# A change to a kernel

A Trainium2 kernel in raw Bass. Each change is traced through the code before it is run; then its result is given, and at the end why.

## The inputs

From the reference program:

~~~python
kernel_name = 'mk_gnn_preln_d1_gnn_r32_3dbe6e'
~~~

The reference program's inputs, by name, type and shape:

~~~text
x: float32 [625, 768]
src: int32 [20000]
dst: int32 [20000]
L0_gnn_W1s: float32 [768, 768]
L0_gnn_b1s: float32 [768]
L0_gnn_W1d: float32 [768, 768]
L0_gnn_b1d: float32 [768]
L0_gnn_attn1: float32 [8, 96]
L0_gnn_ln1_w: float32 [768]
L0_gnn_ln1_b: float32 [768]
L0_gnn_Wos: float32 [768, 768]
L0_gnn_bos: float32 [768]
L0_gnn_Wod: float32 [768, 768]
L0_gnn_bod: float32 [768]
L0_gnn_attno: float32 [1, 768]
L0_gnn_lno_w: float32 [768]
L0_gnn_lno_b: float32 [768]
~~~

## The kernel

This version passes the check below. Parts that the changes do not touch are left out, as marked.

~~~python
import concourse.bass as bass
from concourse import mybir
from contextlib import ExitStack
def gnn_kernel(nc, x, src, dst, W1s, b1s, W1d, b1d, attn1, ln1_w, ln1_b,
               Wos, bos, Wod, bod, attno, lno_w, lno_b, out):
    f32, bf16, i32 = mybir.dt.float32, mybir.dt.bfloat16, mybir.dt.int32
    ALU, ACT, AX = mybir.AluOpType, mybir.ActivationFunctionType, mybir.AxisListType
    ds = bass.ds
    P = 128
    N, D = x.shape
    E = src.shape[0]
    NC = -(-N // P)
    NLAST = N - (NC - 1) * P
    KC = D // P
    H1 = attn1.shape[0]
    G = 4
    QT = -(-((E + (G - 1) * N) // G) // P)
    ROW = D + 8
    HALF = ROW // 2
    EP = 125
    ET = E // EP
    assert EP * ET == E and N <= NC * P and QT * P * G >= E
    LO = 32
    HI = NC * P // LO
    NEG = -1.0e30
    EPS = 1e-5
    RING = 3
    LOOPS = QT // RING
    SIX = 2 * RING
    ITEMS = QT + NC - 1
    src_sorted = nc.dram_tensor("src_sorted", [E + ET, 1], i32).ap()
    src_win = nc.dram_tensor("src_win", [E + 1, G], i32).ap()
    fs_table = [nc.dram_tensor(f"fs_table{l}", [NC * P, ROW], f32).ap() for l in range(2)]
    fd_table = [nc.dram_tensor(f"fd_table{l}", [NC * P, ROW], f32).ap() for l in range(2)]
    h_saved = nc.dram_tensor("h_saved", [P, NC * D], f32).ap()
    ctx = ExitStack()
    with ctx:
        def sb(name, shape, dt=f32):
            return ctx.enter_context(nc.sbuf_tensor(name, shape, dt))
        def sem(name):
            return ctx.enter_context(nc.semaphore(name))
        vres = sb("vres", [P, QT, ROW])
        gring = sb("gring", [P, RING, G, ROW])
        fring = sb("fring", [P, RING, ROW])
# ... lines 45 to 48 left out
        srcq = sb("srcq", [P, QT, G], i32)
        dstrow = sb("dstrow", [P, QT], i32)
        dstq = sb("dstq", [P, QT])
        ident = sb("ident", [P, P])
        slotidx = sb("slotidx", [P, RING, G + 1], i32)
# ... lines 54 to 66 left out
        ps = ctx.enter_context(nc.psum_tensor("ps", [P, 8, 512], f32))
# ... lines 68 to 73 left out
            def __init__(self, flat):
                self.flat, self.at = flat, 0
# ... lines 76 to 92 left out
        xt = cv([NC, D])
# ... lines 94 to 100 left out
        lnw, lnb = lnwb[:, 0:D], lnwb[:, D:2 * D]
        stats = cv([NC, 12])
        mv = cv([NC, 2])
        rstd = cv([NC])
        shift = cv([NC])
# ... lines 106 to 111 left out
        oh_hi = cv([ET, HI], bf16)
# ... lines 113 to 120 left out
        digitf = ch([2, ET])
# ... lines 122 to 141 left out
        first = cz([2, NC])
# ... lines 143 to 157 left out
        iota_lo = cz([P])
# ... lines 159 to 172 left out
            v["sm"] = cg([QT, 2])
            v["back"] = cg([2, H])
            v["w"] = cg([QT, H])
            v["iota"] = cg([P])
            v["hot"] = cg([RING, P])
            v["zrow"] = cg([512], bf16)
            return v
        wts = gflat[:, 0:2 * KC * D].rearrange("p (m k n) -> p m k n", m=2, k=KC)
        edges_in = sem("edges_in")
        x_in = sem("x_in")
        pad_ready = sem("pad_ready")
        params_in = [sem(f"params_in{l}") for l in range(2)]
        attn_in = sem("attn_in")
        ln_in = sem("ln_in")
        weights_in = [[sem(f"weights_in{l}_{m}") for m in range(2)] for l in range(2)]
        consts_ready = sem("consts_ready")
        pool_step = sem("pool_step")
        dve_step = sem("dve_step")
        act_step = sem("act_step")
        digits_ready = sem("digits_ready")
# ... lines 193 to 210 left out
        var_ready = sem("var_ready")
        sd_ready = sem("sd_ready")
        h_ready = [sem(f"h_ready{l}") for l in range(2)]
        norm_ready = sem("norm_ready")
# ... lines 215 to 218 left out
        proj_read = sem("proj_read")
        tbl_ready = sem("tbl_ready")
        tbl_stored = [sem(f"tbl_stored{k}") for k in range(4)]
        prep_done = sem("prep_done")
        idx_ready = [sem(f"idx_ready{l}") for l in range(2)]
        rows_in_a = [[sem(f"rows_in_a{l}_{r}") for r in range(RING)] for l in range(2)]
        rows_in_b = [[sem(f"rows_in_b{l}_{r}") for r in range(RING)] for l in range(2)]
# ... lines 226 to 231 left out
        sum_mm = [sem(f"sum_mm{l}") for l in range(2)]
# ... lines 233 to 240 left out
        w_mm = sem("w_mm")
        w_ready = sem("w_ready")
        wT_ready = sem("wT_ready")
        comb_const = sem("comb_const")
        hot_ready = [sem(f"hot_ready{l}") for l in range(2)]
        item_mm = [sem(f"item_mm{l}") for l in range(2)]
        mean_ready = sem("mean_ready")
        elu_exp = sem("elu_exp")
        kept_in = sem("kept_in")
        y_ready = sem("y_ready")
        y_stored = sem("y_stored")
        heads = (H1, 1)
        ACT_EDGES = (G - 1, G)
        PER = (12, 10)
        params = ((W1s, b1s, W1d, b1d, attn1, ln1_w, ln1_b), (Wos, bos, Wod, bod, attno, lno_w, lno_b))
        class Link:
            def __init__(self, eng, s):
                self.eng, self.s, self.n = eng, s, 0
            def __call__(self, ins):
                self.need(self.note(ins))
            def note(self, ins):
                self.n += 1
                ins.then_inc(self.s, 1)
                return self.n
            def need(self, count):
                self.eng.wait_ge(self.s, count)
        def bc(ap, axis, n):
            v = ap.unsqueeze(axis)
            shape = list(v.shape)
            shape[axis] = n
            return v.to_broadcast(shape)
        def stored_target(l, k):
            per_layer = len([n for n in range(2 * NC) if n % 4 == k])
            return 16 * per_layer * (l + 1)
        def kept(c):
            return fflat[:, c * D:(c + 1) * D] if c < RING else zflat[:, (c - RING) * D:(c - RING + 1) * D]
        def gmx(l):
            return gmax[:, :, :] if l == 0 else gmax[:, :, :].rearrange("p t h -> p (t h)")[:, 0:QT].unsqueeze(2)
        block = ctx.enter_context(nc.Block())
        @block.sync
        def _(sp):
            sp.dma_start(dst_e[0:EP, :], dst.rearrange("(p t) -> p t", t=ET)).then_inc(edges_in, 16)
            sp.wait_ge(consts_ready, 1)
            sp.dma_start(dst_n[0:EP - 1, :], dst[1:1 + (EP - 1) * ET].rearrange("(p t) -> p t", t=ET))\
                .then_inc(edges_in, 16)
            sp.dma_start(dst_n[EP - 1:EP, 0:ET - 1], dst[1 + (EP - 1) * ET:E].rearrange("(a t) -> a t", a=1))\
                .then_inc(edges_in, 16)
            sp.dma_start(src_e[0:EP, :], src.rearrange("(p t) -> p t", t=ET)).then_inc(edges_in, 16)
            sp.dma_start(xt[:, 0:NC - 1, :], x[0:(NC - 1) * P, :].rearrange("(c p) d -> p c d", p=P))\
                .then_inc(x_in, 16)
            sp.wait_ge(pad_ready, 1)
            sp.dma_start(xt[0:NLAST, NC - 1, :], x[(NC - 1) * P:N, :]).then_inc(x_in, 16)
            def load_biases(l):
                for to, of in ((bias[:, 0, :], params[l][1]), (bias[:, 1, :], params[l][3])):
                    sp.dma_start(to, of.partition_broadcast(P)).then_inc(params_in[l], 16)
            def load_attention(l):
                sp.dma_start(a08[:, :], params[l][4].rearrange("h d -> (h d)").partition_broadcast(P))\
                    .then_inc(attn_in, 16)
            def load_weights(l, which=(0, 1)):
                for m in which:
                    sp.dma_start(wts[:, m, :, :], params[l][2 * m].rearrange("(k p) n -> p k n", p=P))\
                        .then_inc(weights_in[l][m], 16)
            load_weights(0, (0,))
            load_biases(0)
            load_attention(0)
            load_weights(0, (1,))
            sp.wait_ge(edges_in, 64)
            sp.dma_start(src_sorted[0:E, :].rearrange("(p t) a -> p (t a)", t=ET), src_e[0:EP, :])\
                .then_inc(src_copied, 16)
            sp.dma_start(src_sorted[E:E + ET, :].rearrange("(a t) o -> a (t o)", a=1), srcwin[0:1, 0:ET])\
                .then_inc(src_copied, 16)
            sp.wait_ge(order_known, 1)
            sp.dma_start(srcwin[0:EP, 0:ET], src_sorted[0:E, :].rearrange("(p t) a -> p (t a)", t=ET))\
# ... lines 314 to 323 left out
            for l in range(2):
                for n in range(2 * NC):
                    c, m = n // 2, n % 2
                    to = (fs_table, fd_table)[m][l]
                    sp.wait_ge(tbl_ready, 2 * NC * l + n + 1)
                    sp.dma_start(to[c * P:(c + 1) * P, :], tbl[:, n % 4, :]).then_inc(tbl_stored[n % 4], 16)
                sp.wait_ge(dlt_ready[l], QT)
                if l == 0:
                    load_attention(1)
                    sp.wait_ge(h_stored, 16)
                    sp.dma_start(fflat[:, 0:RING * D], h_saved[:, 0:RING * D]).then_inc(kept_in, 16)
                    sp.dma_start(zflat[:, 0:(NC - RING) * D], h_saved[:, RING * D:NC * D]).then_inc(kept_in, 16)
                else:
                    sp.dma_start(fflat[:, 0:RING * D].rearrange("p (c d) -> p c d", c=RING),
                                 x[0:RING * P, :].rearrange("(c p) d -> p c d", p=P)).then_inc(kept_in, 16)
                    for c in range(RING, NC):
                        k = P if c < NC - 1 else NLAST
                        sp.dma_start(kept(c)[0:k, :], x[c * P:c * P + k, :]).then_inc(kept_in, 16)
                sp.wait_ge(item_mm[l], ITEMS)
                sp.dma_start(lnw, params[l][5].partition_broadcast(P)).then_inc(ln_in, 16)
                sp.dma_start(lnb, params[l][6].partition_broadcast(P)).then_inc(ln_in, 16)
                if l == 0:
                    load_weights(1)
                    load_biases(1)
            for c in range(NC):
                k = P if c < NC - 1 else NLAST
                sp.wait_ge(y_ready, c + 1)
                sp.dma_start(out[c * P:c * P + k, :], xt[0:k, c, :]).then_inc(y_stored, 16)
            sp.wait_ge(y_stored, 16 * NC)
        @block.gpsimd
        def _(po):
            step = Link(po, pool_step)
            def take_wait(k=0):
                return nc.gpsimd.tensor_tensor(turn[:, k + 1:k + 2], turn[:, 0:1], turn[:, 0:1], ALU.add)
            step(nc.gpsimd.memset(turn[:, :], 0))
            step(nc.gpsimd.memset(dst_n[96:P, :], 1 << 20))
            nc.gpsimd.memset(srcwin[:, :], 0).then_inc(consts_ready, 1)
            step(nc.gpsimd.memset(ident[:, :], 0.0))
            step(nc.gpsimd.affine_select(out=ident[:, :], in_=ident[:, :], compare_op=ALU.not_equal, fill=1.0,
# ... lines 363 to 375 left out
            step(nc.gpsimd.iota(qidx, pattern=[[P, QT]], base=0, channel_multiplier=1,
                                allow_small_or_imprecise_dtypes=True))
            nc.gpsimd.memset(zeroQ, 0.0).then_inc(consts_ready, 1)
            po.wait_ge(src_copied, 32)
            po.wait_ge(flag_ready, 1)
            not_sorted = po.value_load(flag[0:1, 0:1])
            with po.If(not_sorted > 0):
                with po.Fori(0, ET) as i:
                    po.wait_ge(pos_ready, i + 1)
                    take_wait().then_inc(turn_done, 1)
                    po.indirect_dma_start(src_sorted, bass.IndirectOffsetOnAxis(ap=pos_i[0:EP, :], axis=0),
                                          src_c[0:EP, :], None).then_inc(scattered, 16)
                    po.wait_ge(turn_done, i + 1)
                po.wait_ge(scattered, 16 * ET)
                po.sem_inc(order_known, 1)
            with po.Else():
                po.sem_inc(order_known, 1)
            po.wait_ge(win_stored, 32)
            po.wait_ge(e0_ready, 1)
            for t in range(QT):
                po.indirect_dma_start(srcq[:, t, :], None, src_win,
                                      bass.IndirectOffsetOnAxis(ap=e0i[:, t:t + 1], axis=0)).then_inc(srcq_in, 16)
            po.wait_ge(srcq_in, 16 * QT)
            def gathers(l, t, u, trip, first):
                if first:
                    for k in range(4):
                        po.wait_ge(tbl_stored[k], stored_target(l, k))
                nc.gpsimd.tensor_copy(slotidx[:, u, 0:G],
                                      srcq[:, ds(t, 1), :].rearrange("p a g -> p (a g)"))\
                    .then_inc(idx_ready[l], 1)
                nc.gpsimd.tensor_copy(slotidx[:, u, G:G + 1], dstrow[:, ds(t, 1)]).then_inc(idx_ready[l], 1)
                po.wait_ge(idx_ready[l], t * 2 + 2)
                if not first:
                    po.wait_ge(sum_mm[l], (t - RING) * G + 2)
                take_wait()
                po.indirect_dma_start(fring[:, u, :], None, fd_table[l],
                                      bass.IndirectOffsetOnAxis(ap=slotidx[:, u, G:G + 1], axis=0))\
                    .then_inc(rows_in_a[l][u], 16)
                for j in range(G):
                    if j == 2 and not first:
                        po.wait_ge(sum_mm[l], (t - RING + 1) * G)
                        take_wait(1)
                    po.indirect_dma_start(gring[:, u, j, :], None, fs_table[l],
                                          bass.IndirectOffsetOnAxis(ap=slotidx[:, u, j:j + 1], axis=0))\
                        .then_inc((rows_in_a, rows_in_b)[j // 2][l][u], 16)
            def linear(l, t, u, trip):
                H = heads[l]
                po.wait_ge(rows_in_a[l][u], (trip + 1) * 48)
                po.wait_ge(rows_in_b[l][u], (trip + 1) * 32)
                nc.gpsimd.tensor_tensor(lin[:, u, :, 0:H], gring[:, u, :, D:D + H],
                                        bc(fring[:, u, D:D + H], 1, G), ALU.add).then_inc(lin_step[l], 1)
                po.wait_ge(lin_step[l], t + 1)
                po.wait_ge(prep_done, 1)
                mk = mask[:, ds(t, 1), :].rearrange("p a g -> p (a g)")
                nc.gpsimd.tensor_tensor(lin[:, u, :, 0:H], lin[:, u, :, 0:H],
                                        bc(mk, 2, H), ALU.add).then_inc(lin_ready[l], 1)
            def weigh3(t, u):
                po.wait_ge(exp_done[0], t + 1)
                row = gring[:, u, G - 1, 0:D].rearrange("p (h d) -> p h d", h=H1)
                nc.gpsimd.tensor_tensor(row, row, bc(gring[:, u, G - 1, D:D + H1], 2, D // H1), ALU.mult)\
                    .then_inc(prod3_ready, 1)
            for l in range(2):
                gathers(l, 0, 0, 0, True)
                gathers(l, 1, 1, 0, True)
                linear(l, 0, 0, 0)
                gathers(l, 2, 2, 0, True)
                if l == 0:
                    weigh3(0, 0)
                linear(l, 1, 1, 0)
                with po.Fori(1, LOOPS) as i:
                    for u in range(RING):
                        gathers(l, i * RING + u, u, i, False)
                        if l == 0:
                            weigh3(i * RING + (u - 2), (u - 2) % RING)
                        prev = (u - 1) % RING
                        linear(l, i * RING + (u - 1), prev, i if u else i - 1)
                for t in range(LOOPS * RING, QT):
                    gathers(l, t, t % RING, t // RING, False)
                    if l == 0:
                        weigh3(t - 2, (t - 2) % RING)
                    linear(l, t - 1, (t - 1) % RING, (t - 1) // RING)
                linear(l, QT - 1, (QT - 1) % RING, (QT - 1) // RING)
                if l == 0:
                    weigh3(QT - 2, (QT - 2) % RING)
                    weigh3(QT - 1, (QT - 1) % RING)
                cb = combine_views(heads[l])
                po.wait_ge(sum_mm[l], (QT - 1) * G)
                nc.gpsimd.memset(cb["zrow"][0:1, :], 0.0).then_inc(comb_const, 1)
                nc.gpsimd.iota(cb["iota"], pattern=[[1, P]], base=0, channel_multiplier=0,
                               allow_small_or_imprecise_dtypes=True).then_inc(comb_const, 1)
        @block.scalar
        def _(act):
            step = Link(act, act_step)
            def sqrt_var(n, of):
                act.wait_ge(var_ready, n)
                nc.scalar.activation(of, of, ACT.Sqrt).then_inc(sd_ready, 1)
            def copy_hT(l, c):
                act.wait_ge(hT_mm, NC * l + c + 1)
                b = 2 * (c % 2)
                nc.scalar.activation(hT[:, :, c * P:(c + 1) * P],
                                     psf[:, b * 512:b * 512 + D].rearrange("p (k n) -> p k n", k=KC),
                                     ACT.Copy).then_inc(hT_ready, 1)
            def weigh(l, t, u):
                H = heads[l]
                act.wait_ge(dlt_ready[l], t + 1)
                if l == 0:
                    nc.scalar.activation(gring[:, u, :, D:D + H], dlt[:, u, :, 0:H], ACT.Exp).then_inc(exp_done[l], 1)
                    act.wait_ge(exp_done[l], t + 1)
                    for j in range(ACT_EDGES[l]):
                        for h in range(H):
# ... lines 486 to 489 left out
                else:
                    nc.scalar.activation(dlt[:, u, :, 0:1], dlt[:, u, :, 0:1], ACT.Exp).then_inc(exp_done[l], 1)
                    act.wait_ge(exp_done[l], t + 1)
                    for j in range(G):
                        nc.scalar.activation(gring[:, u, j, :], gring[:, u, j, :], ACT.Copy,
                                             scale=dlt[:, u, j, 0:1]).then_inc(prod_ready[l], 1)
            def save(l, t, u):
                act.wait_ge(sum_mm[l], (t + 1) * G)
                b = 2 * u
                row = vres[:, ds(t, 1), :].rearrange("p a n -> p (a n)")
                nc.scalar.activation(row[:, 0:HALF], ps[:, b, 0:HALF], ACT.Copy)
                nc.scalar.activation(row[:, HALF:ROW], ps[:, b + 1, 0:HALF], ACT.Copy).then_inc(sum_saved[l], 1)
            sqrt_var(1, rstd)
            act.wait_ge(norm_ready, 1)
            for c in range(NC):
                nc.scalar.activation(ht[:, c, :], xt[:, c, :], ACT.Relu, bias=shift[:, c:c + 1],
                                     scale=rstd[:, c:c + 1]).then_inc(h_ready[0], 1)
            for c in range(NC):
                copy_hT(0, c)
            for l in range(2):
                for k in range(4):
                    act.wait_ge(tbl_stored[k], stored_target(l, k))
                weigh(l, 0, 0)
                for t in range(1, RING):
                    weigh(l, t, t)
                    save(l, t - 1, t - 1)
                with act.Fori(1, LOOPS) as i:
# ... lines 517 to 522 left out
                save(l, QT - 1, (QT - 1) % RING)
                cb = combine_views(heads[l])
                act.wait_ge(w_arg, l + 1)
                nc.scalar.activation(cb["mT"][0:QT, :, :], cb["mT"][0:QT, :, :], ACT.Exp).then_inc(wT_ready, 1)
                for c in range(NC):
                    act.wait_ge(mean_ready, NC * l + c + 1)
                    step(nc.scalar.activation(expneg[:, c, :], xt[:, c, :], ACT.Relu, scale=-1.0))
                    nc.scalar.activation(expneg[:, c, :], expneg[:, c, :], ACT.Exp, scale=-1.0).then_inc(elu_exp, 1)
                for c in range(NC):
                    sqrt_var(NC * l + c + 2, rstd[:, c:c + 1])
                    if l == 0 and c:
                        copy_hT(1, c - 1)
                if l == 0:
                    copy_hT(1, NC - 1)
        @block.vector
        def _(ve):
            step = Link(ve, dve_step)
            tt, ts = nc.vector.tensor_tensor, nc.vector.tensor_scalar
            def pick(to, of, less):
                part = picked[:, :]
                step(nc.vector.memset(to[:, :], 0.0))
                for c in range(NC):
                    step(ts(part, chunkof[:, c:c + QT], float(c), None, ALU.is_equal))
                    if less:
                        step(nc.vector.scalar_tensor_tensor(part, of, -less * c, part, ALU.add, ALU.mult))
                    else:
                        step(tt(part, of, part, ALU.mult))
                    step(tt(to[:, c:c + QT], to[:, c:c + QT], part, ALU.add))
            def var_of(c):
                for k in range(2):
                    got = step.note(nc.vector.bn_stats(stats[:, c, 6 * k:6 * k + 6],
                                                       xt[:, c, k * (D // 2):(k + 1) * (D // 2)]))
                return got
            nc.vector.memset(xt[96:P, NC - 1, :], 0.0).then_inc(pad_ready, 1)
            step(nc.vector.memset(zero8, 0.0))
            def table_consts(l):
                ve.wait_ge(attn_in, 16 * (l + 1))
                step(ts(a02, a08[:, :], 0.2, None, ALU.mult))
                step(ts(a08[:, :], a08[:, :], 0.8, None, ALU.mult))
                for k in range(4):
                    step(nc.vector.memset(tbl[:, k, D:ROW], 1.0))
            def table(l, n):
                H = heads[l]
                m, k = n % 2, n % 4
                ve.wait_ge(params_in[l], 32)
                if n >= 4:
                    ve.wait_ge(tbl_stored[k], stored_target(l, k) - 16 * (len(range(n, 2 * NC, 4))))
                ve.wait_ge(proj_mm, 2 * NC * l + n + 1)
                b = 4 + 2 * (n % 2)
                for hf in range(2):
                    last = tt(tbl[:, k, hf * (D // 2):(hf + 1) * (D // 2)], ps[:, b + hf, 0:D // 2],
                              bias[:, m, hf * (D // 2):(hf + 1) * (D // 2)], ALU.add)
                    if hf == 0:
                        step.note(last)
                last.then_inc(proj_read, 1)
                ve.wait_ge(proj_read, 2 * NC * l + n + 1)
                step(tt(tmp, tbl[:, k, 0:D], a02, ALU.mult))
                nc.vector.reduce_sum(tbl[:, k, D:D + H], tmp.rearrange("p (h d) -> p h d", h=H),
                                     axis=AX.X).then_inc(tbl_ready, 1)
                ve.wait_ge(tbl_ready, 2 * NC * l + n + 1)
            ve.wait_ge(edges_in, 64)
            ve.wait_ge(consts_ready, 2)
            step(tt(unsorted_e[0:EP, :], dst_e[0:EP, :], dst_n[0:EP, :], ALU.is_gt))
            step(nc.vector.reduce_sum(nodecnt[0:EP, :], unsorted_e[0:EP, :], axis=AX.X))
            step(ts(digit[0:EP, 0, :], dst_e[0:EP, :], LO - 1, None, ALU.bitwise_and))
            step(ts(digit[0:EP, 1, :], dst_e[0:EP, :], LO.bit_length() - 1, None, ALU.logical_shift_right))
            step(nc.vector.tensor_copy(digitf[0:EP, :, :], digit[0:EP, :, :]))
            tt(oh_lo[0:EP, :, :], bc(iota_lo[0:EP, 0:LO], 1, ET), bc(digitf[0:EP, 0, :], 2, LO),
               ALU.is_equal).then_inc(digits_ready, 1)
            ve.wait_ge(x_in, 32)
            for c in range(NC):
                step.need(var_of(c))
                step(nc.vector.bn_aggr(mv[:, c, :], stats[:, c, :]))
            ts(rstd.unsqueeze(2), mv[:, :, 1:2], EPS, None, ALU.add).then_inc(var_ready, 1)
            ve.wait_ge(sd_ready, 1)
            step(nc.vector.reciprocal(rstd, rstd))
            nc.vector.scalar_tensor_tensor(shift, mv[:, :, 0], -1.0, rstd, ALU.mult, ALU.mult).then_inc(norm_ready, 1)
            tt(oh_hi[0:EP, :, :], bc(iota_lo[0:EP, 0:HI], 1, ET), bc(digitf[0:EP, 1, :], 2, HI),
               ALU.is_equal).then_inc(digits_ready, 1)
            table_consts(0)
            table(0, 0)
            ve.wait_ge(hist_done, 1)
            nc.vector.tensor_copy(flag[0:1, :], ps[0:1, 1, 0:1]).then_inc(flag_ready, 1)
            nc.vector.tensor_copy(cnt32[0:LO, :], ps[0:LO, 0, 0:HI]).then_inc(prep_in, 1)
            ve.wait_ge(hist_done, 2)
            step(nc.vector.tensor_copy(cnt[:, 0, :], ps[:, 2, 0:NC]))
            step(ts(cnt_i, cnt[:, 0, :], float(G - 1), None, ALU.add))
            step(ts(cnt_i, cnt_i, G.bit_length() - 1, None, ALU.logical_shift_right))
# ... lines 611 to 623 left out
            with ve.If(not_sorted > 0):
                for c in range(NC):
                    ts(rank[:, c, :], ident[:, :], first[:, 0, c:c + 1], None, ALU.mult).then_inc(base_in, 1)
                ve.wait_ge(base_mm, 1)
                nc.vector.tensor_copy(base.rearrange("p a b -> p (a b)"), psf[:, 0:NC * P])\
                    .then_inc(base_in, 1)
                with ve.Fori(0, ET) as i:
# ... lines 631 to 633 left out
                    tt(jd, oh_lo[0:EP, ds(i, 1), :].to_broadcast([EP, HI, LO]),
                       bc(oh_hi[0:EP, ds(i, 1), :].rearrange("p a c -> p (a c)"), 2, LO), ALU.mult).then_inc(joint_ready, 1)
                    ve.wait_ge(joint_mm, i + 1)
                    flat = lambda v: v[0:EP, :, :].rearrange("p a b -> p (a b)")
                    tt(flat(rank), psf[0:EP, 0:NC * P], flat(base), ALU.add).then_inc(base_in, 1)
                    ve.wait_ge(base_in, NC + 2 + i * 7)
                    tt(flat(rank), flat(rank), flat(joint), ALU.mult).then_inc(base_in, 1)
                    ve.wait_ge(base_in, NC + 3 + i * 7)
                    nc.vector.reduce_sum(pos_f[0:EP, :], flat(rank), axis=AX.X).then_inc(base_in, 1)
                    ve.wait_ge(base_in, NC + 4 + i * 7)
                    nc.vector.tensor_copy(pos_i[0:EP, :], pos_f[0:EP, :]).then_inc(base_in, 1)
# ... lines 645 to 664 left out
            step(tt(wB[:, :, 2, :], ohB[:, 0:NC, :], bc(cnt[:, 1, :], 2, QT), ALU.mult))
            tt(wB2, ohB[:, NC:2 * NC, :], bc(cnt[:, 0, :], 2, QT), ALU.mult).then_inc(prep_in, 1)
            ve.wait_ge(win_in, 32)
            for j in range(G):
# ... lines 669 to 684 left out
            step(tt(left, q[:, 3, :], e0, ALU.subtract))
            ts(e0i, e0, float(E), None, ALU.min).then_inc(e0_ready, 1)
            table(0, 1)
            step(tt(mask[:, :, :], bc(iota4, 1, QT), bc(left, 2, G), ALU.is_ge))
# ... lines 689 to 701 left out
            def logits(l, t, u, trip, first=False):
                H = heads[l]
# ... lines 704 to 706 left out
                def mark(ins):
                    k[0] += 1
                    ins.then_inc(loop_step[l], 1)
                    return k[0]
                def need(count):
                    ve.wait_ge(loop_step[l], base + count)
                def add(j):
                    return mark(tt(z[:, j % 2, :], gring[:, u, j, 0:D], fring[:, u, 0:D], ALU.add))
                def weigh(j):
                    kw = dict(accum_out=redu[:, j, 0:1]) if l else {}
                    if j < G - 1 or l:
                        return mark(nc.vector.scalar_tensor_tensor(z[:, j % 2, :], z[:, j % 2, :], 0.0, a08[:, :],
                                                                   ALU.max, ALU.mult, **kw))
                    halves = lambda v: v.rearrange("p (h n) -> p h n", h=2)
                    ve.wait_ge(z_added, t + 1)
                    nc.vector.scalar_tensor_tensor(halves(z[:, j % 2, :]), ps[:, 6:8, 0:D // 2], 0.0, halves(a08[:, :]),
                                                   ALU.max, ALU.mult, **kw).then_inc(z_used, 1)
                def total(j):
                    return mark(nc.vector.tensor_reduce(redu[:, j, :], z[:, j % 2, :].rearrange("p (h d) -> p h d", h=H),
                                                        axis=AX.X, op=ALU.add))
                ago = not first
                tl, ul = t - 1, (u - 1) % RING
                def logit():
                    ve.wait_ge(lin_ready[l], tl + 1)
                    return mark(tt(lgt[:, :, 0:H], redu[:, :, 0:H], lin[:, ul, :, 0:H], ALU.add))
                def largest():
                    return mark(nc.vector.tensor_reduce(mnow[:, 0:H], lgt[:, :, 0:H].rearrange("p g h -> p h g"),
                                                        axis=AX.X, op=ALU.max))
# ... lines 735 to 766 left out
                else:
                    ve.wait_ge(rows_in_b[l][u], (trip + 1) * 32)
                    need(b1)
                    a3 = add(3)
# ... lines 771 to 777 left out
            def finish(l, t, u):
                H = heads[l]
                tt(dlt[:, u, :, 0:H], lgt[:, :, 0:H], bc(mnow[:, 0:H], 1, G), ALU.subtract).then_inc(dlt_ready[l], 1)
                nc.vector.tensor_copy(gmx(l)[:, ds(t, 1), :].rearrange("p a h -> p (a h)"), mnow[:, 0:H])\
                    .then_inc(gmax_saved[l], 1)
            def segments(l):
                H = heads[l]
                cb = combine_views(H)
                T = QT
# ... lines 787 to 790 left out
                step(nc.vector.tensor_copy(dq, ps[0:T, 2, 0:P]))
                ve.wait_ge(sum_mm[l], (QT - 2) * G)
                step(nc.vector.memset(brk[0:T, :], 1.0))
                step(tt(b3[:, :, 1:P], bc(dq[:, 1:P], 1, H), bc(dq[:, 0:P - 1], 1, H), ALU.not_equal))
# ... lines 795 to 798 left out
                step(nc.vector.tensor_tensor_scan(fl(cb["fwd"]), brk[0:T, 0:H * P], fl(cb["mT"]), NEG, ALU.add, ALU.max))
                ve.wait_ge(sum_mm[l], (QT - 1) * G)
                step(nc.vector.tensor_tensor_scan(fl(cb["seg"])[:, ::-1], brk[0:T, 1:H * P + 1][:, ::-1],
                                                  fl(cb["fwd"])[:, ::-1], NEG, ALU.add, ALU.max))
# ... lines 803 to 833 left out
            def hot(l, i, u, first, scale_tile):
                H = heads[l]
# ... lines 836 to 852 left out
            def nodes(l):
                H = heads[l]
# ... lines 855 to 859 left out
                for c in range(NC):
                    pc = psf[:, c * D:(c + 1) * D].rearrange("p (h d) -> p h d", h=H)
                    tt(xt[:, c, :].rearrange("p (h d) -> p h d", h=H), pc, bc(dn[:, c, :], 2, D // H), ALU.mult)\
                        .then_inc(mean_ready, 1)
                ve.wait_ge(kept_in, (32, 32 + 16 * (1 + NC - RING))[l])
                for c in range(NC + 1):
                    b = c - 1
                    if c < NC:
                        v = xt[:, c, :]
                        ve.wait_ge(mean_ready, NC * l + c + 1)
                        ve.wait_ge(elu_exp, NC * l + c + 1)
                        now = step.note(nc.vector.scalar_tensor_tensor(v, v, 0.0, expneg[:, c, :], ALU.max, ALU.add))
                    if c:
                        w = xt[:, b, :]
                        ve.wait_ge(sd_ready, NC * l + b + 2)
                        ago = step.note(nc.vector.reciprocal(rstd[:, b:c], rstd[:, b:c]))
                    if c < NC:
                        step.need(now)
                        if l == 0:
                            now = step.note(nc.vector.scalar_tensor_tensor(v, v, -1.0, kept(c), ALU.add, ALU.add))
                        else:
                            now = step.note(ts(v, v, -1.0, None, ALU.add))
                    if c:
                        step.need(ago)
# ... lines 884 to 887 left out
                    if c:
                        ve.wait_ge(ln_in, 32 * (l + 1))
                        step.need(ago)
                        ago = step.note(tt(w, w, lnw, ALU.mult))
                    if c < NC:
                        step.need(now)
                        now = step.note(nc.vector.bn_aggr(mv[:, c, :], stats[:, c, :]))
                    if c:
                        step.need(ago)
                        if l == 0:
                            tt(ht[:, b, :], w, lnb, ALU.add).then_inc(h_ready[1], 1)
                        else:
                            ago = step.note(tt(w, w, lnb, ALU.add))
                    if c < NC:
                        step.need(now)
                        ts(rstd[:, c:c + 1], mv[:, c, 1:2], EPS, None, ALU.add).then_inc(var_ready, 1)
                    if c and l:
                        step.need(ago)
                        tt(w, w, kept(b), ALU.add).then_inc(y_ready, 1)
                    if l == 0 and c == NC - 2:
                        table_consts(1)
                        table(1, 0)
            for l in range(2):
                for n in range(1 if l else 2, 2 * NC):
                    table(l, n)
                for t in range(RING):
                    logits(l, t, t, 0, t == 0)
                with ve.Fori(1, LOOPS) as i:
                    for u in range(RING):
                        logits(l, i * RING + u, u, i)
                for t in range(LOOPS * RING, QT):
                    logits(l, t, t % RING, t // RING)
                H, u, n = heads[l], (QT - 1) % RING, QT * PER[l] - 2
# ... lines 921 to 924 left out
                nc.vector.tensor_reduce(mnow[:, 0:H], lgt[:, :, 0:H].rearrange("p g h -> p h g"),
                                        axis=AX.X, op=ALU.max).then_inc(loop_step[l], 1)
                ve.wait_ge(loop_step[l], n + 2)
                finish(l, QT - 1, u)
# ... lines 929 to 938 left out
        def _(te):
            mm = nc.tensor.matmul
            def transposes(l, c):
                te.wait_ge(h_ready[l], c + 1)
                if c >= 2:
                    te.wait_ge(hT_ready, NC * l + c - 1)
                for k in range(KC):
                    b = 2 * (c % 2) * 512 + k * P
                    last = nc.tensor.transpose(psf[:, b:b + P], ht[:, c, k * P:(k + 1) * P], ident[:, :])
                last.then_inc(hT_mm, 1)
# ... lines 949 to 965 left out
            te.wait_ge(hT_ready, 2)
            te.wait_ge(digits_ready, 2)
            for k in range(ET):
                mm(ps[0:LO, 0, 0:HI], oh_lo[0:EP, k, :], oh_hi[0:EP, k, :], start=(k == 0), stop=(k == ET - 1))
            mm(ps[:, 1, 0:1], ones[0:EP, :], nodecnt[0:EP, :], start=True, stop=True).then_inc(hist_done, 1)
            te.wait_ge(prep_in, 1)
            for r in range(P // LO):
# ... lines 973 to 977 left out
            mm(ps[:, 1, 0:2 * NC], ones, c2, start=True, stop=True)
            mm(ps[:, 3, 0:2 * NC], tri_strict, c2, start=True, stop=True).then_inc(prep_mm, 1)
            te.wait_ge(flag_ready, 1)
            not_sorted = te.value_load(flag[0:1, 0:1])
# ... lines 982 to 1006 left out
            mm(ps[:, 2, 0:4 * QT], ones, fi, start=True, stop=True)
            mm(ps[:, 3, 0:4 * QT], tri_incl, fi, start=True, stop=True).then_inc(prep_mm, 1)
            project(0, 2)
            te.wait_ge(e0_ready, 1)
            transposes(0, 2)
            def add_rows(l, t, u, trip, first):
                if l:
                    return
                te.wait_ge(rows_in_a[l][u], (trip + 1) * 48)
                te.wait_ge(rows_in_b[l][u], (trip + 1) * 32)
                if not first:
                    te.wait_ge(z_used, t)
                for hf in range(2):
                    at = slice(hf * (D // 2), (hf + 1) * (D // 2))
                    mm(ps[:, 6 + hf, 0:D // 2], ident[:, :], gring[:, u, G - 1, at], start=True, stop=False)
                    last = mm(ps[:, 6 + hf, 0:D // 2], ident[:, :], fring[:, u, at], start=False, stop=True)
                last.then_inc(z_added, 1)
            def sums(l, t, u, first):
                if not first:
                    te.wait_ge(sum_saved[l], t - (RING - 1))
                for j in range(G):
                    if j < ACT_EDGES[l]:
                        te.wait_ge(prod_ready[l], t * ACT_EDGES[l] + (j + 1))
                    else:
                        te.wait_ge(prod3_ready, t + 1)
                    for hf in range(2):
                        last = mm(ps[:, 2 * u + hf, 0:HALF], ident[:, :], gring[:, u, j, hf * HALF:(hf + 1) * HALF],
                                  start=(j == 0), stop=(j == G - 1), skip_group_check=True)
                    last.then_inc(sum_mm[l], 1)
            def item_trip(l, i0, n):
                why = "the items are made on the chip within these bounds"
                _, where = nc.values_load_multi_w_load_instructions(
                    items[0:1, ds(i0, n), :].rearrange("p i k -> p (i k)"), engines=(mybir.EngineType.PE,),
                    min_val=0, max_val=QT - 1, skip_runtime_bounds_check_because=why)
                for u in range(n):
                    C = nc.s_assert_within(where[2 * u + 1], 0, NC - 1, skip_runtime_bounds_check_because=why)
                    item(l, i0 + u, u % RING, where[2 * u], C)
            def item(l, i, u, T, C):
                cb = combine_views(heads[l])
                te.wait_ge(hot_ready[l], i + 1)
                te.wait_ge(comb_const, 2 * l + 2)
                row = vres[:, ds(T, 1), :].rearrange("p a n -> p (a n)")
                third = D // 3
                for k in range(3):
                    mm(psf[:, ds(C * D + k * third, third)], cb["hot"][:, u, :], row[:, k * third:(k + 1) * third],
                       start=False, stop=False, skip_group_check=True)
                dn = row[:, D:ROW] if l == 0 else row[:, D + 1:D + 2]
                mm(psf[:, ds(C * 8 + NC * D, dn.shape[1])], cb["hot"][:, u, :], dn,
                   start=False, stop=False, skip_group_check=True).then_inc(item_mm[l], 1)
            for l in range(2):
                H = heads[l]
# ... lines 1058 to 1094 left out
                def clear(b):
                    mm(ps[:, b, :], cb["zrow"][0:1, 0:P], cb["zrow"][0:1, :], start=True, stop=False,
                       skip_group_check=True)
# ... lines 1098 to 1109 left out
_INS = ['x', 'src', 'dst', 'L0_gnn_W1s', 'L0_gnn_b1s', 'L0_gnn_W1d', 'L0_gnn_b1d', 'L0_gnn_attn1', 'L0_gnn_ln1_w',
        'L0_gnn_ln1_b', 'L0_gnn_Wos', 'L0_gnn_bos', 'L0_gnn_Wod', 'L0_gnn_bod', 'L0_gnn_attno', 'L0_gnn_lno_w',
        'L0_gnn_lno_b']
def kernel(**inputs):
# ... lines 1114 to 1119 left out
    for name in _INS:
        a = _np.ascontiguousarray(inputs[name])
        arrays[f"in_{name}_dram"] = a
        args.append(nc.dram_tensor(f"in_{name}_dram", a.shape, _mybir.dt.from_np(a.dtype), kind="ExternalInput").ap())
    out = nc.dram_tensor("out_0_dram", inputs['x'].shape, _mybir.dt.float32, kind="ExternalOutput").ap()
# ... lines 1125 to 1128 left out
~~~

## The check

Each version is built for the chip and then run in the instruction-level simulator with its race detector on. The run must end, and the outputs must be finite and agree with the reference within bounds. A version can fail by a data race, a semaphore race, a deadlock, NaN or inf, wrong values, a read of memory that it has not written, or a refusal by the build. The simulator fills memory that was never written with NaN and refuses most reads of bytes that still belong to an earlier tile.

## Change 1, to the kernel above

~~~diff
--- before.py
+++ after.py
@@ -179,7 +179,7 @@
             return v
         wts = gflat[:, 0:2 * KC * D].rearrange("p (m k n) -> p m k n", m=2, k=KC)
         edges_in = sem("edges_in")
-        x_in = sem("x_in")
+        x_in = [sem(f"x_in{k}") for k in range(3)]
         pad_ready = sem("pad_ready")
         params_in = [sem(f"params_in{l}") for l in range(2)]
         attn_in = sem("attn_in")
@@ -247,6 +247,7 @@
         mean_ready = sem("mean_ready")
         elu_exp = sem("elu_exp")
         kept_in = sem("kept_in")
+        kept_biased = sem("kept_biased")
         y_ready = sem("y_ready")
         y_stored = sem("y_stored")
         heads = (H1, 1)
@@ -286,10 +287,7 @@
             sp.dma_start(dst_n[EP - 1:EP, 0:ET - 1], dst[1 + (EP - 1) * ET:E].rearrange("(a t) -> a t", a=1))\
                 .then_inc(edges_in, 16)
             sp.dma_start(src_e[0:EP, :], src.rearrange("(p t) -> p t", t=ET)).then_inc(edges_in, 16)
-            sp.dma_start(xt[:, 0:NC - 1, :], x[0:(NC - 1) * P, :].rearrange("(c p) d -> p c d", p=P))\
-                .then_inc(x_in, 16)
-            sp.wait_ge(pad_ready, 1)
-            sp.dma_start(xt[0:NLAST, NC - 1, :], x[(NC - 1) * P:N, :]).then_inc(x_in, 16)
+            sp.dma_start(xt[:, 0, :], x[0:P, :]).then_inc(x_in[0], 16)
             def load_biases(l):
                 for to, of in ((bias[:, 0, :], params[l][1]), (bias[:, 1, :], params[l][3])):
                     sp.dma_start(to, of.partition_broadcast(P)).then_inc(params_in[l], 16)
@@ -301,6 +299,10 @@
                     sp.dma_start(wts[:, m, :, :], params[l][2 * m].rearrange("(k p) n -> p k n", p=P))\
                         .then_inc(weights_in[l][m], 16)
             load_weights(0, (0,))
+            sp.dma_start(xt[:, 1:NC - 1, :], x[P:(NC - 1) * P, :].rearrange("(c p) d -> p c d", p=P))\
+                .then_inc(x_in[1], 16)
+            sp.wait_ge(pad_ready, 1)
+            sp.dma_start(xt[0:NLAST, NC - 1, :], x[(NC - 1) * P:N, :]).then_inc(x_in[2], 16)
             load_biases(0)
             load_attention(0)
             load_weights(0, (1,))
@@ -396,23 +398,47 @@
                 po.indirect_dma_start(srcq[:, t, :], None, src_win,
                                       bass.IndirectOffsetOnAxis(ap=e0i[:, t:t + 1], axis=0)).then_inc(srcq_in, 16)
             po.wait_ge(srcq_in, 16 * QT)
-            def gathers(l, t, u, trip, first):
-                if first:
-                    for k in range(4):
-                        po.wait_ge(tbl_stored[k], stored_target(l, k))
+            def first_gathers(l):
+                assert G * ROW <= KC * D
+                for t in range(RING):
+                    nc.gpsimd.tensor_copy(slotidx[:, t, 0:G], srcq[:, t, :]).then_inc(idx_ready[l], 1)
+                    nc.gpsimd.tensor_copy(slotidx[:, t, G:G + 1], dstrow[:, t:t + 1]).then_inc(idx_ready[l], 1)
+                for k in (0, 2):
+                    po.wait_ge(tbl_stored[k], stored_target(l, k))
+                po.wait_ge(idx_ready[l], 2 * RING)
+                take_wait()
+                def sources(t):
+                    for j in range(G):
+                        po.indirect_dma_start(gring[:, t, j, :], None, fs_table[l],
+                                              bass.IndirectOffsetOnAxis(ap=slotidx[:, t, j:j + 1], axis=0))\
+                            .then_inc((rows_in_a, rows_in_b)[j // 2][l][t], 16)
+                def destinations(t):
+                    po.indirect_dma_start(fring[:, t, :], None, fd_table[l],
+                                          bass.IndirectOffsetOnAxis(ap=slotidx[:, t, G:G + 1], axis=0))\
+                        .then_inc(rows_in_a[l][t], 16)
+                sources(0)
+                for k in (1, 3):
+                    po.wait_ge(tbl_stored[k], stored_target(l, k))
+                take_wait(1)
+                destinations(0)
+                destinations(1)
+                sources(1)
+                linear(l, 0, 0, 0)
+                destinations(2)
+                sources(2)
+            def gathers(l, t, u, trip):
                 nc.gpsimd.tensor_copy(slotidx[:, u, 0:G],
                                       srcq[:, ds(t, 1), :].rearrange("p a g -> p (a g)"))\
                     .then_inc(idx_ready[l], 1)
                 nc.gpsimd.tensor_copy(slotidx[:, u, G:G + 1], dstrow[:, ds(t, 1)]).then_inc(idx_ready[l], 1)
                 po.wait_ge(idx_ready[l], t * 2 + 2)
-                if not first:
-                    po.wait_ge(sum_mm[l], (t - RING) * G + 2)
+                po.wait_ge(sum_mm[l], (t - RING) * G + 2)
                 take_wait()
                 po.indirect_dma_start(fring[:, u, :], None, fd_table[l],
                                       bass.IndirectOffsetOnAxis(ap=slotidx[:, u, G:G + 1], axis=0))\
                     .then_inc(rows_in_a[l][u], 16)
                 for j in range(G):
-                    if j == 2 and not first:
+                    if j == 2:
                         po.wait_ge(sum_mm[l], (t - RING + 1) * G)
                         take_wait(1)
                     po.indirect_dma_start(gring[:, u, j, :], None, fs_table[l],
@@ -435,22 +461,19 @@
                 nc.gpsimd.tensor_tensor(row, row, bc(gring[:, u, G - 1, D:D + H1], 2, D // H1), ALU.mult)\
                     .then_inc(prod3_ready, 1)
             for l in range(2):
-                gathers(l, 0, 0, 0, True)
-                gathers(l, 1, 1, 0, True)
-                linear(l, 0, 0, 0)
-                gathers(l, 2, 2, 0, True)
+                first_gathers(l)
                 if l == 0:
                     weigh3(0, 0)
                 linear(l, 1, 1, 0)
                 with po.Fori(1, LOOPS) as i:
                     for u in range(RING):
-                        gathers(l, i * RING + u, u, i, False)
+                        gathers(l, i * RING + u, u, i)
                         if l == 0:
                             weigh3(i * RING + (u - 2), (u - 2) % RING)
                         prev = (u - 1) % RING
                         linear(l, i * RING + (u - 1), prev, i if u else i - 1)
                 for t in range(LOOPS * RING, QT):
-                    gathers(l, t, t % RING, t // RING, False)
+                    gathers(l, t, t % RING, t // RING)
                     if l == 0:
                         weigh3(t - 2, (t - 2) % RING)
                     linear(l, t - 1, (t - 1) % RING, (t - 1) // RING)
@@ -463,6 +486,10 @@
                 nc.gpsimd.memset(cb["zrow"][0:1, :], 0.0).then_inc(comb_const, 1)
                 nc.gpsimd.iota(cb["iota"], pattern=[[1, P]], base=0, channel_multiplier=0,
                                allow_small_or_imprecise_dtypes=True).then_inc(comb_const, 1)
+            po.wait_ge(ln_in, 64)
+            po.wait_ge(kept_in, 32 + 16 * (1 + NC - RING))
+            for c in range(NC):
+                nc.gpsimd.tensor_tensor(kept(c), kept(c), lnb, ALU.add).then_inc(kept_biased, 1)
         @block.scalar
         def _(act):
             step = Link(act, act_step)
@@ -499,12 +526,19 @@
                 row = vres[:, ds(t, 1), :].rearrange("p a n -> p (a n)")
                 nc.scalar.activation(row[:, 0:HALF], ps[:, b, 0:HALF], ACT.Copy)
                 nc.scalar.activation(row[:, HALF:ROW], ps[:, b + 1, 0:HALF], ACT.Copy).then_inc(sum_saved[l], 1)
-            sqrt_var(1, rstd)
-            act.wait_ge(norm_ready, 1)
-            for c in range(NC):
+            def h_of(c):
+                act.wait_ge(norm_ready, c + 1)
                 nc.scalar.activation(ht[:, c, :], xt[:, c, :], ACT.Relu, bias=shift[:, c:c + 1],
                                      scale=rstd[:, c:c + 1]).then_inc(h_ready[0], 1)
-            for c in range(NC):
+            sqrt_var(1, rstd[:, 0:1])
+            h_of(0)
+            copy_hT(0, 0)
+            for c in range(1, NC):
+                sqrt_var(c + 1, rstd[:, c:c + 1])
+                if c > 1:
+                    h_of(c - 1)
+            h_of(NC - 1)
+            for c in range(1, NC):
                 copy_hT(0, c)
             for l in range(2):
                 for k in range(4):
@@ -529,7 +563,7 @@
                     step(nc.scalar.activation(expneg[:, c, :], xt[:, c, :], ACT.Relu, scale=-1.0))
                     nc.scalar.activation(expneg[:, c, :], expneg[:, c, :], ACT.Exp, scale=-1.0).then_inc(elu_exp, 1)
                 for c in range(NC):
-                    sqrt_var(NC * l + c + 2, rstd[:, c:c + 1])
+                    sqrt_var(NC * (l + 1) + c + 1, rstd[:, c:c + 1])
                     if l == 0 and c:
                         copy_hT(1, c - 1)
                 if l == 0:
@@ -553,6 +587,16 @@
                     got = step.note(nc.vector.bn_stats(stats[:, c, 6 * k:6 * k + 6],
                                                        xt[:, c, k * (D // 2):(k + 1) * (D // 2)]))
                 return got
+            def deviation(c):
+                ve.wait_ge(x_in[0 if c == 0 else 2 if c == NC - 1 else 1], 16)
+                step.need(var_of(c))
+                step(nc.vector.bn_aggr(mv[:, c, :], stats[:, c, :]))
+                ts(rstd[:, c:c + 1], mv[:, c, 1:2], EPS, None, ALU.add).then_inc(var_ready, 1)
+            def normalizer(c):
+                ve.wait_ge(sd_ready, c + 1)
+                step(nc.vector.reciprocal(rstd[:, c:c + 1], rstd[:, c:c + 1]))
+                nc.vector.scalar_tensor_tensor(shift[:, c:c + 1], mv[:, c, 0:1], -1.0, rstd[:, c:c + 1],
+                                               ALU.mult, ALU.mult).then_inc(norm_ready, 1)
             nc.vector.memset(xt[96:P, NC - 1, :], 0.0).then_inc(pad_ready, 1)
             step(nc.vector.memset(zero8, 0.0))
             def table_consts(l):
@@ -587,18 +631,17 @@
             step(ts(digit[0:EP, 0, :], dst_e[0:EP, :], LO - 1, None, ALU.bitwise_and))
             step(ts(digit[0:EP, 1, :], dst_e[0:EP, :], LO.bit_length() - 1, None, ALU.logical_shift_right))
             step(nc.vector.tensor_copy(digitf[0:EP, :, :], digit[0:EP, :, :]))
+            deviation(0)
+            tt(oh_hi[0:EP, :, :], bc(iota_lo[0:EP, 0:HI], 1, ET), bc(digitf[0:EP, 1, :], 2, HI),
+               ALU.is_equal).then_inc(digits_ready, 1)
+            normalizer(0)
             tt(oh_lo[0:EP, :, :], bc(iota_lo[0:EP, 0:LO], 1, ET), bc(digitf[0:EP, 0, :], 2, LO),
                ALU.is_equal).then_inc(digits_ready, 1)
-            ve.wait_ge(x_in, 32)
-            for c in range(NC):
-                step.need(var_of(c))
-                step(nc.vector.bn_aggr(mv[:, c, :], stats[:, c, :]))
-            ts(rstd.unsqueeze(2), mv[:, :, 1:2], EPS, None, ALU.add).then_inc(var_ready, 1)
-            ve.wait_ge(sd_ready, 1)
-            step(nc.vector.reciprocal(rstd, rstd))
-            nc.vector.scalar_tensor_tensor(shift, mv[:, :, 0], -1.0, rstd, ALU.mult, ALU.mult).then_inc(norm_ready, 1)
-            tt(oh_hi[0:EP, :, :], bc(iota_lo[0:EP, 0:HI], 1, ET), bc(digitf[0:EP, 1, :], 2, HI),
-               ALU.is_equal).then_inc(digits_ready, 1)
+            for c in range(1, NC):
+                deviation(c)
+                if c > 1:
+                    normalizer(c - 1)
+            normalizer(NC - 1)
             table_consts(0)
             table(0, 0)
             ve.wait_ge(hist_done, 1)
@@ -871,7 +914,7 @@
                         now = step.note(nc.vector.scalar_tensor_tensor(v, v, 0.0, expneg[:, c, :], ALU.max, ALU.add))
                     if c:
                         w = xt[:, b, :]
-                        ve.wait_ge(sd_ready, NC * l + b + 2)
+                        ve.wait_ge(sd_ready, NC * (l + 1) + b + 1)
                         ago = step.note(nc.vector.reciprocal(rstd[:, b:c], rstd[:, b:c]))
                     if c < NC:
                         step.need(now)
@@ -897,18 +940,17 @@
                         if l == 0:
                             tt(ht[:, b, :], w, lnb, ALU.add).then_inc(h_ready[1], 1)
                         else:
-                            ago = step.note(tt(w, w, lnb, ALU.add))
+                            ve.wait_ge(kept_biased, b + 1)
+                            tt(w, w, kept(b), ALU.add).then_inc(y_ready, 1)
                     if c < NC:
                         step.need(now)
                         ts(rstd[:, c:c + 1], mv[:, c, 1:2], EPS, None, ALU.add).then_inc(var_ready, 1)
-                    if c and l:
-                        step.need(ago)
-                        tt(w, w, kept(b), ALU.add).then_inc(y_ready, 1)
-                    if l == 0 and c == NC - 2:
-                        table_consts(1)
-                        table(1, 0)
+                    if l == 0 and c >= NC - 2 and c < NC:
+                        if c == NC - 2:
+                            table_consts(1)
+                        table(1, c - (NC - 2))
             for l in range(2):
-                for n in range(1 if l else 2, 2 * NC):
+                for n in range(2, 2 * NC):
                     table(l, n)
                 for t in range(RING):
                     logits(l, t, t, 0, t == 0)
~~~

### Trace

**Step 1. Hunks in order.**
- `x_in` becomes three semaphores, and `kept_biased` is new.
- SP: the x load is split into chunk 0, chunks 1..NC-2 and the last chunk. The `wts` half m=0 is loaded between the first two.
- Pool: `first_gathers` replaces the three first trips. Among others, it touches `slotidx`, `gring`, `fring`, `turn`, `idx_ready`, `tbl_stored`, `rows_in_a` and `rows_in_b`.
- Pool tail: `kept(c) += lnb`, counted by `kept_biased`.
- ACT: sqrt and relu run per chunk, and `copy_hT(0, 0)` moves up. The later `sqrt_var` counts change.
- DVE: `deviation` and `normalizer` run per chunk, and `oh_hi` and `oh_lo` swap.
- DVE nodes: `sd_ready` counts change, the lnb add goes away in layer 1, and `table(1, 1)` moves into the loop.

**Step 2. The x loads.** Do all rows of `xt` arrive before they are read? `deviation(c)` waits for 16 on semaphore 0, 1 or 2, and each semaphore has exactly one DMA. The Trainium skill's DMA page says only the full 16 means that all data landed. The last chunk's load still follows `sp.wait_ge(pad_ready, 1)`, so the memset of partitions 96..127 precedes it. The `wts` load no longer follows `pad_ready`, but that increment belongs to a memset of `xt` alone. Nothing is lost there.

**Step 3. Sqrt handshake, layer 0.**
- DVE: `deviation(0)` gives var 1. `oh_hi` follows, then `normalizer(0)` waits for sd 1 and gives norm 1. Next come `deviation(1)` (var 2), `deviation(2)` (var 3) and `normalizer(1)`, which waits for sd 2.
- ACT: `sqrt_var(1)`, `h_of(0)` at norm 1, `copy_hT(0,0)` at hT_mm 1, `sqrt_var(2)`, `sqrt_var(3)`, `h_of(1)` at norm 2.
- Could both block? var 3 is issued before DVE waits for sd 2, and sd 2 needs only var 2. At a later c, var c+1 precedes `normalizer(c-1)`. The last `h_of(NC-1)` needs norm NC, from the closing `normalizer(NC-1)`.
- `copy_hT(0,0)` needs only h_ready 1 through `transposes(0, 0)`. The call site on the tensor queue is unseen, but the waits for `hT_ready` 2 and `digits_ready` 2 are printed after that block.

The reciprocal passes through `step` before `shift` is computed, so norm c+1 covers both operands of the activation. All operands are [P, 1] fp32 columns.

**Step 4. Layer counts.** The prologue now increments `var_ready` and `sd_ready` NC times instead of once. Layer 0, chunk 0 therefore needs NC+1, and `NC * (l + 1) + c + 1` gives that. DVE's `NC * (l + 1) + b + 1` matches it. Layer 1 begins at 2NC+1, also matching.

**Step 5. Swapped one-hots.** `digitf` is complete after its `step`. Tensor waits for `digits_ready` 2, so the order of the two increments is immaterial. Formerly `oh_hi` read `digitf` beside ACT's writes of `ht`; now `oh_lo` does. The two digit planes lie next to each other in one view.

**Step 6. Does anything lose the order "all relus before the first hT copy"?** `hist_done` follows `hT_ready` 2, hence `copy_hT(0,1)`, which still follows `h_of(NC-1)`. Before that, `table(0, 0)` may write `tmp` and `tbl` while later relus run. Layer 1's `table(1, 0)` already writes `tmp` while `xt`, `rstd` and `ht` are live, so an overlap with those would already have done damage in layer 1. The view of `tmp` itself is left out.

**Step 7. Early source gather against the weights.** `wts` shares `gflat` with `gring`. Slot 0 holds G·ROW = 4(D+8) words, and the assert keeps it within the KC·D words of half m=0. That half is read by even n only. Even n go to tables k = 0 and 2, and `for k in (0, 2)` waits for their full stored targets, which come after their matmuls. `fs_table[l]` is complete by the same wait. Slots 1 and 2, and `fring`, follow k = 1 and 3. This closes for both layers.

**Step 8. Counts in `first_gathers`.** The six copies raise `idx_ready` to 6, which is awaited; t=3 later waits for 8. Slot 0 gets 16 from its destination and 32 from j=0,1, making 48 on `rows_in_a`, and 32 on `rows_in_b`. `linear(l,0,0,0)` waits for exactly these. t=3 keeps both `sum_mm` waits without the `first` test.

**Step 9. `slotidx` rewritten early in layer 1.** Could a layer-0 gather still be reading its indices? `linear` for QT-3, QT-2 and QT-1 ran on the same queue and waited for the full 48 and 32 of each slot's trip. Those gathers have finished.

**Step 10. `dstrow` read early in layer 0.** The copy `slotidx[:, t, G:G + 1], dstrow[:, t:t + 1]` formerly followed every `tbl_stored` wait. It now follows `e0_ready` and `srcq_in`, but no `tbl_stored` wait. `srcq` is covered by the latter. The writer of `dstrow` is in left-out lines. If it comes before `ts(e0i, ...)` and is stepped, `e0_ready` covers it. If it comes after, beside the mask lines, the read is unordered and the indices may be unwritten. `prep_done` is awaited only later, in `linear`. The printed lines do not decide this.

**Step 11. Pool tail.** `ln_in` reaches 64 over both layers. `kept_in` reaches 32 + 16(1+NC-RING), which is the sum of all its loads. Every byte is SBUF fp32, legal on GpSimd, and each core reads its own partitions. `kept(NC-1)` beyond NLAST holds earlier content, as the old DVE add also read, and those rows are not stored. DVE waits for `kept_biased` b+1 after `step.need(ago)` for the lnw product, so `y_ready` marks the finished row. Addition order changes only rounding.

**Step 12. `table(1, 1)` at c = NC-1.** It needs proj_mm 2NC+2, hence chunk 0's hT and the second weight half. By then h_ready[1] is NC-1, and var for chunk NC-1 has been issued just before. SP has no wait on layer 1's `tbl_ready` counts ahead of its layer-1 weight and bias loads. Its banks 6 and 7 held means that the earlier loop had already read. `kept(NC-1)` was consumed earlier in the same trip. The tensor order in layer 1 is partly left out; only demanding the last transpose before project 1 would block it. The later loop from n=2 neither repeats nor skips a table.

**Step 13. Weighing.** No printed line yields a fault. The riskiest new access is the early `dstrow` copy, which only an unseen writer ahead of `e0_ready` closes; failing that, a data race comes first. The other bold access, slot 0 over the weights, is closed by the wait for k in (0, 2) and the assert. A pass is the likelier forecast.

Verdict before the run: it passes the check (chance of passing: 66 in 100).

### Result

The version passed the check.

## Why change 1 passed

A near version failed with a data race:

~~~text
RaceCondition: Single-core race (core 0)
WRITE(gring) without proper synchronization with prior op READ(gring) which is PE instruction #318, but this WRITE is only synchronized with PE instructions through #317. The current op is SDMA packets on SWDGE queue 0 (qPoolDynamic) engines 0,1,2,3,4,5,6,7,8,9,10,11,12,13,14,15 (#48 on engine 0).
Prior Instruction I-3503 :  PE Matmult wait:S[proj_read]>=8 out=[dt.float32@ps_set+3072:[[4096, 128], [1, 384]]] in=[dt.float32@gring_set+4608:[[9312, 128], [1, 384]], dt.float32@vres_set+8192:[[33368, 128], [1, 128]]] start_tensor_calc=True stop_tensor_calc=False tile_size=(128, 128) tile_position=(0, 0) 
[cut]
~~~

From that version to this one:

~~~diff
--- before.py
+++ after.py
@@ -400,4 +400,5 @@
             po.wait_ge(srcq_in, 16 * QT)
             def first_gathers(l):
+                assert G * ROW <= KC * D
                 for t in range(RING):
                     nc.gpsimd.tensor_copy(slotidx[:, t, 0:G], srcq[:, t, :]).then_inc(idx_ready[l], 1)
@@ -417,5 +418,4 @@
                         .then_inc(rows_in_a[l][t], 16)
                 sources(0)
-                sources(1)
                 for k in (1, 3):
                     po.wait_ge(tbl_stored[k], stored_target(l, k))
@@ -423,4 +423,5 @@
                 destinations(0)
                 destinations(1)
+                sources(1)
                 linear(l, 0, 0, 0)
                 destinations(2)
~~~

The riskiest place is `sources(0)`, issued before the waits for k = 1 and 3, because `wts` and `gring` share memory. The message gives the sizes. A PE half is 384 wide, so D = 768, ROW = 776 and KC = 6; a `gring` row of 9312 elements is three slots of 3104. Weight half m = 0 fills elements 0 to 4607 and half m = 1 starts at 4608. Slot 0 ends at 3103, inside half 0, as `assert G * ROW <= KC * D` demands. Even n alone read that half, and `for k in (0, 2)` waits until their tables are stored, which also completes `fs_table[l]`.

Slot 1 covers 3104 to 6207 and so reaches into half 1. The near version issued `sources(1)` before `for k in (1, 3)`. Its message names PE #318 reading `gring_set+4608`, the first word of half 1, and writing bank 6 (3072 / 512), the bank of odd n. The gather was ordered only through #317. Here `sources(1)` follows the waits for k = 1 and 3. A `tbl_stored` count for odd n comes after `tbl_ready`, which comes after `proj_mm`, so the odd matmuls have read their weights.

The deciding rule is the message's, for a gather against a matmul: the gather's write needs synchronization with the matmul's prior read of the same bytes. The overlap and the waits come from the code.

On a chip. No chip run of this version is shown, and a pass in the simulator leaves that open.

The trace in hindsight. The forecast was right. Step 7 decided it: slot 0 lies within half m = 0, even n read that half, and slots 1 and 2 follow the waits for k = 1 and 3. Step 8's 48, 32, 6 and 8, and step 11's 64 and 32 + 16(1+NC-RING), recount correctly.

Step 10 rested on left-out lines, the writer of `dstrow`; the pass settles that the checker finds no race or unwritten read there. The view of `tmp` in step 6 and the tensor order in step 12 were also unseen, and the run reports no fault in them.

To carry over. When gathers are moved ahead of a wait into a buffer that shares memory with weights, compute each slot's element range against each weight half, and check that the waits kept ahead of that gather cover every matmul reading a half it touches.
